# Ordering the in-place weight sum and identity add on the Vector engine, in a seven-product residual LoRA kernel with hand-written semaphores

A Trainium2 kernel in raw Bass, reviewed for correctness before it was run.

## The reference

~~~python
import numpy as np
import jax
import jax.numpy as jnp
def _softmax(x, axis=-1):
    return jax.nn.softmax(x, axis=axis)
def _gelu(x):
    return jax.nn.gelu(x, approximate=True)
def _silu(x):
    return jax.nn.silu(x)
def _sigmoid(x):
    return jax.nn.sigmoid(x)
def _layernorm(x, axis=-1, eps=1e-05):
    m = jnp.mean(x, axis=axis, keepdims=True)
    v = jnp.var(x, axis=axis, keepdims=True)
    return (x - m) / jnp.sqrt(v + eps)
def _scatter_add(tgt, idx, src, axis=0):
    return tgt.at[idx].add(src)
def _segment_sum(src, seg, n):
    return jax.ops.segment_sum(src, seg, n)
kernel_name = 'mk_cond_resid_d2_seqx_r2_60581c'
def setup_inputs(seed: int=0):
    np.random.seed(seed)
    _w = jnp.asarray
    def _rec_inputs():
        import jax
        import jax.numpy as jnp
        _rk = jax.random.key(seed)
        x = -7.109e-05 + 0.9999 * jax.random.normal(jax.random.fold_in(_rk, 1), (8, 512, 2048), jnp.float32)
        _lenS = 512 - jax.random.randint(jax.random.fold_in(_rk, 7), (8,), 0, max(1, 512 // 4) + 1, jnp.int32)
        _lenS2 = 512 - jax.random.randint(jax.random.fold_in(_rk, 8), (8,), 0, max(1, 512 // 4) + 1, jnp.int32)
        itok_B_4_50 = jax.random.randint(jax.random.fold_in(_rk, 11), (8,), 4, 51, jnp.int32)
        itok_B_0_23 = jax.random.randint(jax.random.fold_in(_rk, 12), (8,), 0, 24, jnp.int32)
        return (x, itok_B_4_50, itok_B_0_23)
    x, itok_B_4_50, itok_B_0_23 = _rec_inputs()
    def _L0_cond_setup():
        import jax, jax.numpy as jnp
        import numpy as np
        RANK = 16
        ALPHA = 16.0
        SCALING = ALPHA / RANK
        key = jax.random.key(seed)
        k1, k2, k3, k4 = jax.random.split(key, 4)
        batch, n_tok, d_in, d_out, n_adapters, rank = (8, 1024, 2048, 2048, 64, RANK)
        x = jax.random.normal(k1, (batch, n_tok, d_in), dtype=jnp.float32)
        A = jax.random.normal(k2, (n_adapters, d_out, rank), dtype=jnp.float32) * 0.02
        B = jax.random.normal(k3, (n_adapters, rank, d_in), dtype=jnp.float32)
        adapter_ids = jax.random.randint(k4, (batch,), 0, n_adapters, dtype=jnp.int32)
        return {'x': x, 'A': A, 'B': B, 'adapter_ids': adapter_ids}
    _L0_cond_all = _L0_cond_setup()
    _L0_cond_in = {k: v for k, v in _L0_cond_all.items() if k in ('A', 'B')}
    del _L0_cond_all
    def _L1_cond_setup():
        import jax, jax.numpy as jnp
        import numpy as np
        R = 16
        ALPHA = 32
        SCALING = ALPHA / R
        SLOTS = 32
        IN_F = 2048
        OUT_F = 2048
        B, T = (8, 512)
        key = jax.random.key(seed)
        k1, k2, k3, k4, k5, k6 = jax.random.split(key, 6)
        x = jax.random.normal(k1, (B, T, IN_F), dtype=jnp.float32)
        adapter_mapping = jax.random.randint(k2, (B,), 0, SLOTS, dtype=jnp.int32)
        W = jax.random.normal(k3, (OUT_F, IN_F), dtype=jnp.float32) * 0.02
        b = jax.random.normal(k4, (OUT_F,), dtype=jnp.float32) * 0.02
        lora_As = jax.random.normal(k5, (SLOTS, IN_F, R), dtype=jnp.float32) * 0.02
        lora_Bs = jax.random.normal(k6, (SLOTS, R, OUT_F), dtype=jnp.float32) * 0.02
        return {'x': x, 'adapter_mapping': adapter_mapping, 'W': W, 'b': b, 'lora_As': lora_As, 'lora_Bs': lora_Bs}
    _L1_cond_all = _L1_cond_setup()
    _L1_cond_in = {k: v for k, v in _L1_cond_all.items() if k in ('W', 'b', 'lora_As', 'lora_Bs')}
    del _L1_cond_all
    return {'x': x, 'itok_B_4_50': itok_B_4_50, 'itok_B_0_23': itok_B_0_23, 'L0_cond_A': _L0_cond_in['A'], 'L0_cond_B': _L0_cond_in['B'], 'L1_cond_W': _L1_cond_in['W'], 'L1_cond_b': _L1_cond_in['b'], 'L1_cond_lora_As': _L1_cond_in['lora_As'], 'L1_cond_lora_Bs': _L1_cond_in['lora_Bs']}
def reference(x, itok_B_4_50, itok_B_0_23, L0_cond_A, L0_cond_B, L1_cond_W, L1_cond_b, L1_cond_lora_As, L1_cond_lora_Bs):
    import jax
    import jax.numpy as jnp
    def _L0_cond_ref(x, A, B, adapter_ids):
        import jax, jax.numpy as jnp
        import numpy as np
        RANK = 16
        ALPHA = 16.0
        SCALING = ALPHA / RANK
        B_req = B[adapter_ids]
        A_req = A[adapter_ids]
        Bx = jnp.einsum('bni,bri->bnr', x, B_req)
        out = jnp.einsum('bnr,bor->bno', Bx, A_req)
        return out * SCALING
    def _L1_cond_ref(x, adapter_mapping, W, b, lora_As, lora_Bs):
        import jax, jax.numpy as jnp
        import numpy as np
        R = 16
        ALPHA = 32
        SCALING = ALPHA / R
        SLOTS = 32
        IN_F = 2048
        OUT_F = 2048
        B, T = (8, 512)
        base_out = jnp.einsum('bti,oi->bto', x, W) + b
        A = lora_As[adapter_mapping]
        Bm = lora_Bs[adapter_mapping]
        lora_h = jnp.einsum('bti,bir->btr', x, A)
        lora_out = jnp.einsum('btr,bro->bto', lora_h, Bm)
        return base_out + lora_out * SCALING
    x = x + _L0_cond_ref(x, L0_cond_A, L0_cond_B, itok_B_4_50)
    x = x + _L1_cond_ref(x, itok_B_0_23, L1_cond_W, L1_cond_b, L1_cond_lora_As, L1_cond_lora_Bs)
    return x
_drawn_inputs = setup_inputs
def setup_inputs(seed=0):
    import zlib
    import numpy as np
    out = dict(_drawn_inputs(seed))
    spreads = {}
    factors = {'L1_cond_b': 8.0}
    for name, (base, spread) in spreads.items():
        noise = np.random.default_rng([zlib.crc32(name.encode()), seed]).standard_normal(out[name].shape)
        drawn = base * np.exp(spread * noise) if base else spread * noise
        out[name] = jnp.asarray(drawn.astype(out[name].dtype))
    for name, factor in factors.items():
        out[name] = (out[name] * factor).astype(out[name].dtype)
    return out
~~~

## The kernel before

This version failed with a data race:

~~~text
RaceCondition: Single-core race (core 0)
READ(w_one0) without proper synchronization with prior op WRITE(w_one0) which is DVE instruction #1, but this READ is only synchronized with DVE instructions through #0.
Prior Instruction I-11404 : DVE TensorTensor wait:S[w_two_loaded0]>=16 out=[dt.float32@w_one0_set:[[1024, 128], [1, 1024]]] in=[dt.float32@w_one0_set:[[1024, 128], [1, 1024]], dt.float32@w_two0_set:[[1024, 128], [1, 1024]]] op=AluOpType.subtract  update:S[w_summed]++1
Current Instruction I-11406 : DVE TensorScalarPtr wait:S[identity_loaded]>=16 out=[dt.float32@w_one0_set:[[1024, 128], [1, 128]]] in=[dt.float32@identity_sb_set:[[128, 128], [1, 128]], -1, dt.float32@w_one0_set:[[1024, 128], [1, 128]]] op0=AluOpType.mult reverse0=False op1=AluOpType.add reverse1=False apply_transpose=False is_tensor_scalar_addr=False is_scalar_tensor_tensor=True is_tensor_tensor_scan=False negate_second_output=False  update:S[w_made]++1
~~~

~~~python
from contextlib import ExitStack
import concourse.bass as bass
from concourse import mybir
F32 = mybir.dt.float32
F32R = mybir.dt.float32r
I32 = mybir.dt.int32
ALU = mybir.AluOpType
ACT = mybir.ActivationFunctionType
P = 128
NB = 8
T = 512
D = 2048
C = D // P
R = 16
SCALE1 = 32.0 / R
DMA = 16
GROUPS = NB // 2
PRODUCTS = 7
H = C // 2
CH = H // 2
PER_GROUP = PRODUCTS * H
STEPS = GROUPS * PER_GROUP
W_BLOCKS = [((1, 0), (0, 0)), ((0, 0), (1, 1)), ((0, 0), (0, 1)), ((0, 0), None),
            ((0, 1), (1, 1)), ((1, 1), None), ((1, 0), (1, 1))]
W_SIGN = [ALU.subtract, ALU.add, ALU.add, None, ALU.subtract, None, ALU.add]
W_IDENTITY = [-1.0, 2.0, 1.0, 1.0, -1.0, 1.0, 1.0]
COPIED = [0, 1, 4]
RELEASED = [1, 2, 3, 4, 5, 6]
SUMMED = [0, 1, 2, 4, 6]
KEPT_IN = {0: 1, 1: 1, 2: 1, 4: 0, 6: 0}
STAGED = [1, 2, 3, 5, 6]
STREAMED = [2, 3, 5, 6]
RANKED = [3, 4, 5, 6]
W_ONES, W_TWOS, W_PARTS = 3, 2, 2
X_PARTS = 6
BANKS = 4
X_LOAD_AT = (0, 1, 3, 5)
X_SUM_AT = (2, 4, 5, 6)
X_SPLIT_AT = (2, 4, 7, 7)
def split_at(p):
    return X_SPLIT_AT if p > 1 else (4, 5, 7, 7)
IMAGE = 32
def where(s):
    g, rest = divmod(s, PER_GROUP)
    return (g, *divmod(rest, H))
def turn(n):
    return 2 * (n // 2) + 1 - n % 2
def background(s):
    if s >= STEPS:
        return []
    g, i, o = where(s)
    if g:
        places = (0, 2, 4, 5)
        return [IMAGE + 16 * g + 4 * i + places.index(o)] if i < 4 and o in places else []
    if 4 <= s <= 16:
        counts = (2, 2, 2, 3, 2, 3, 2, 3, 2, 3, 3, 2, 3)
        first = sum(counts[:s - 4])
        return list(range(first, first + counts[s - 4]))
    if 19 <= s <= 22:
        return [IMAGE + 2 * (s - 19), IMAGE + 2 * (s - 19) + 1]
    return [IMAGE + 8 + s - 24] if 24 <= s <= 31 else []
def chunk(z):
    return (None, z) if z < IMAGE else (turn((z - IMAGE) // 8), (z - IMAGE) % 8)
def streamed(z):
    n, k = chunk(z)
    return n is None or (k < 4) == (n % 2 == 1)
STEP_OF = {z: s for s in range(STEPS) for z in background(s)}
STREAM = {z: y for y, z in enumerate(z for z in sorted(STEP_OF) if streamed(z))}
CHUNK_OF_STREAM = {y: z for z, y in STREAM.items()}
def raw_slot(y):
    return y % 3 if y < IMAGE else y % 2
def raw_loads(y):
    return sum(raw_slot(u) == raw_slot(y) for u in range(y + 1))
def raw_before(y):
    return max((u for u in range(y) if raw_slot(u) == raw_slot(y)), default=None)
FIRST = {STEP_OF[IMAGE + 8 * turn(n)]: n for n in range(NB)}
LAST = {STEP_OF[IMAGE + 8 * turn(n) + 7]: n for n in range(NB)}
IMAGE_LAST = {STEP_OF[8 * j + 7]: j for j in range(4)}
RANK_SPLIT = {(2, 7): 3, (4, 0): 4, (5, 0): 5, (6, 0): 6}
def has_sum(s):
    g, i, o = where(s)
    return s >= 0 and i in SUMMED and g <= KEPT_IN[i]
def is_made(s):
    return s >= 0 and (has_sum(s) or where(s)[1] not in SUMMED)
def made_before(s):
    return sum(is_made(t) for t in range(s))
def copied_before(s):
    return sum(where(t)[1] in COPIED for t in range(s))
def released_before(s):
    return sum(where(t)[1] in RELEASED for t in range(s))
def keeps_sum(s):
    return has_sum(s) and where(s)[0] == KEPT_IN[where(s)[1]]
def sums_before(s):
    return sum(has_sum(t) for t in range(s))
SUM_STEPS = [s for s in range(STEPS) if has_sum(s)]
def kept_in_slot(s):
    return sum(keeps_sum(t) for t in range(s % W_ONES, s + 1, W_ONES))
def rank_number(g, i):
    return len(RANKED) * g + RANKED.index(i)
def staged_number(p, r):
    g, i = divmod(p, PRODUCTS)
    return CH * (len(STAGED) * g + STAGED.index(i)) + r
def loads_in_slot(p, r):
    g, i = divmod(p, PRODUCTS)
    return 2 * (len(STREAMED) * g + STREAMED.index(i)) + r // 2
def last_staged(p, r):
    q = CH * p + r - 2
    while q // CH % PRODUCTS not in STAGED:
        q -= CH
    return q
def build(nc, x, ids0, ids1, a0_down, b0, w, w_rows, bias, a1, b1, identity, mask, w_sums, images, out):
    with ExitStack() as ctx:
        def sb(name, shape, dt, stack=ctx):
            return stack.enter_context(nc.sbuf_tensor(name, shape, dt))
        def bank(name):
            return ctx.enter_context(nc.psum_tensor(name, [P, T], F32))
        def sem(name):
            return ctx.enter_context(nc.semaphore(name))
        resident = [sb(f"resident{k}", [P, H, T], F32) for k in range(2)]
        x_stage = [sb(f"x_stage{k}", [P, 2, T], F32) for k in range(2)]
        w_one = [sb(f"w_one{k}", [P, H, P], F32) for k in range(W_ONES)]
        w_two = [sb(f"w_two{k}", [P, H, P], F32) for k in range(W_TWOS)]
        w_hi = [sb(f"w_hi{k}", [P, H, P], F32R) for k in range(W_PARTS)]
        w_lo = [sb(f"w_lo{k}", [P, H, P], F32R) for k in range(W_PARTS)]
        bg_raw = [sb(f"bg_raw{k}", [P, 2, T], F32) for k in range(2)]
        bg_hi = [sb(f"bg_hi{k}", [P, 2, T], F32R) for k in range(2)]
        bg_lo = [sb(f"bg_lo{k}", [P, 2, T], F32R) for k in range(2)]
        down_raw = [sb(f"down_raw{k}", [P, C, R], F32) for k in range(2)]
        sums = [sb(f"sums{k}", [P, H, T], F32) for k in range(3)]
        x_hi = [sb(f"x_hi{k}", [P, 2, T], F32R) for k in range(4)]
        x_lo = [sb(f"x_lo{k}", [P, 2, T], F32R) for k in range(4)]
        with ExitStack() as early:
            a1_raw = sb("a1_raw", [P, NB, C, R], F32, early)
            a0_raw = sb("a0_raw", [P, NB, C, R], F32, early)
            a0_hi = sb("a0_hi", [P, C, NB, R], F32R, early)
            a0_lo = sb("a0_lo", [P, C, NB, R], F32R, early)
            b1_rows = sb("b1_rows", [P, T], F32, early)
            across = sb("across", [P, P], F32, early)
            bg_raw.append(sb("bg_raw2", [P, 2, T], F32, early))
        for k in (4, 5):
            x_hi.append(sb(f"x_hi{k}", [P, 2, T], F32R))
            x_lo.append(sb(f"x_lo{k}", [P, 2, T], F32R))
        down = sb("down", [P, C, 4, 2, R], F32R)
        rank_raw = sb("rank_raw", [96, D // 2], F32)
        rank_w = sb("rank_w", [96, D // 2], F32R)
        rank_x = [sb(f"rank_x{k}", [96, T], F32R) for k in range(2)]
        rank_sum = sb("rank_sum", [2 * R, T], F32)
        sb("after_images", [P, P], F32)
        identity_sb = sb("identity_sb", [P, P], F32R)
        bias_sb = sb("bias_sb", [P, C], F32)
        ids_sb = sb("ids_sb", [1, 2, NB], I32)
        image = b1_rows
        mask_sb = sums[1][:, 0, 0:P]
        a1_cols = sums[1][:, CH:H, :].rearrange("p o t -> p (o t)")
        acc = [bank(f"acc{k}") for k in range(BANKS)]
        down_ps = bank("down_ps")
        image_ps = [bank(f"image_ps{k}") for k in range(2)]
        ids_loaded = sem("ids_loaded")
        bias_loaded = sem("bias_loaded")
        a0_loaded = sem("a0_loaded")
        a1_loaded = sem("a1_loaded")
        mask_loaded = sem("mask_loaded")
        b1_rows_loaded = sem("b1_rows_loaded")
        identity_loaded = sem("identity_loaded")
        a1_ready = sem("a1_ready")
        across_done = sem("across_done")
        across_ready = sem("across_ready")
        a0_hi_ready = sem("a0_hi_ready")
        a0_ready = sem("a0_ready")
        image_done = sem("image_done")
        image_ready = sem("image_ready")
        image_stored = sem("image_stored")
        w_one_loaded = [sem(f"w_one_loaded{k}") for k in range(W_ONES)]
        w_two_loaded = [sem(f"w_two_loaded{k}") for k in range(W_TWOS)]
        w_summed = sem("w_summed")
        w_made = sem("w_made")
        w_kept = [sem(f"w_kept{k}") for k in range(W_ONES)]
        w_hi_ready = sem("w_hi_ready")
        w_ready = sem("w_ready")
        resident_loaded = [[sem(f"resident_loaded{k}_{r}") for r in range(CH)] for k in range(2)]
        x_loaded = [sem(f"x_loaded{k}") for k in range(2)]
        x_summed = sem("x_summed")
        x_hi_ready = sem("x_hi_ready")
        x_ready = sem("x_ready")
        x_used = sem("x_used")
        step_done = sem("step_done")
        copied = sem("copied")
        first_added = sem("first_added")
        bank_free = sem("bank_free")
        out_stored = [sem(f"out_stored{o}") for o in range(H)]
        bg_loaded = [sem(f"bg_loaded{k}") for k in range(3)]
        bg_hi_ready = sem("bg_hi_ready")
        bg_ready = sem("bg_ready")
        bg_used = sem("bg_used")
        down_loaded = sem("down_loaded")
        down_hi_ready = sem("down_hi_ready")
        down_ready = sem("down_ready")
        down_copied = sem("down_copied")
        down_added = sem("down_added")
        rank_x_hi_ready = sem("rank_x_hi_ready")
        rank_x_ready = sem("rank_x_ready")
        rank_loaded = sem("rank_loaded")
        rank_hi_ready = sem("rank_hi_ready")
        rank_ready = sem("rank_ready")
        rank_done = sem("rank_done")
        block = ctx.enter_context(nc.Block())
        def f32(ap):
            return ap.bitcast(F32)
        def x_chunk(n, k, r):
            return x[n][:, H * k + 2 * r:H * k + 2 * r + 2, :]
        def x_source(p, r):
            i = p % PRODUCTS
            if i in STAGED:
                return x_stage[r % 2][:, :, :]
            return resident[1 if i == 0 else 0][:, 2 * r:2 * r + 2, :]
        def bg_source(z):
            n, k = chunk(z)
            if streamed(z):
                return bg_raw[raw_slot(STREAM[z])][:, :, :]
            return resident[n % 2][:, 2 * (k % 4):2 * (k % 4) + 2, :]
        def rank_side(i):
            return (0 if i in (5, 6) else 1), (1 if i in (4, 5) else 0)
        @block.sync
        def _(sp):
            def load_w(s):
                g, i, o = where(s)
                one, two = W_BLOCKS[i]
                if s >= W_ONES:
                    sp.wait_ge(w_ready, s - W_ONES + 1)
                    if keeps_sum(s - W_ONES):
                        sp.wait_ge(w_kept[s % W_ONES], DMA * kept_in_slot(s - W_ONES))
                if two and not has_sum(s):
                    made = PER_GROUP * KEPT_IN[i] + s % PER_GROUP
                    sp.wait_ge(w_kept[made % W_ONES], DMA * kept_in_slot(made))
                    source = w_sums[SUMMED.index(i), o]
                else:
                    source = w[H * one[1] + o][:, H * one[0]:H * (one[0] + 1), :]
                sp.dma_start(w_one[s % W_ONES][:, :, :], source).then_inc(w_one_loaded[s % W_ONES], DMA)
                if has_sum(s):
                    k = sums_before(s)
                    if k >= W_TWOS:
                        sp.wait_ge(w_summed, k - W_TWOS + 1)
                    sp.dma_start(w_two[k % W_TWOS][:, :, :], w[H * two[1] + o][:, H * two[0]:H * (two[0] + 1), :])\
                      .then_inc(w_two_loaded[k % W_TWOS], DMA)
            def keep_sum(s):
                if keeps_sum(s):
                    sp.wait_ge(w_made, made_before(s) + 1)
                    sp.dma_start(w_sums[SUMMED.index(where(s)[1]), where(s)[2]], w_one[s % W_ONES][:, :, :])\
                      .then_inc(w_kept[s % W_ONES], DMA)
            def load_resident(g, k, r):
                if g:
                    sp.wait_ge(x_summed, staged_number(PRODUCTS * (g - 1) + 5 + k, r) + 1)
                sp.dma_start(resident[k][:, 2 * r:2 * r + 2, :], x_chunk(2 * g + k, k, r))\
                  .then_inc(resident_loaded[k][r], DMA)
            def load_x(p, r):
                g, i = divmod(p, PRODUCTS)
                if i not in STREAMED:
                    return
                sp.wait_ge(x_ready, last_staged(p, r) + 1)
                source = x_chunk(2 * g + 1, 0, r) if i < 4 else x_chunk(2 * g, 1, r)
                sp.dma_start(x_stage[r % 2][:, :, :], source).then_inc(x_loaded[r % 2], DMA)
            def load_bg(z):
                if not streamed(z):
                    return
                y = STREAM[z]
                if raw_before(y) is not None:
                    sp.wait_ge(bg_ready, CHUNK_OF_STREAM[raw_before(y)] + 1)
                n, k = chunk(z)
                source = w_rows[k // 8][:, 2 * (k % 8):2 * (k % 8) + 2, :] if n is None \
                    else x_chunk(n, 1 - n % 2, k % 4)
                k = raw_slot(y)
                sp.dma_start(bg_raw[k][:, :, :], source).then_inc(bg_loaded[k], DMA)
            def store(s):
                g, i, o = where(s)
                if i not in RANKED:
                    return
                side, half = rank_side(i)
                k = rank_number(g, i)
                sp.wait_ge(bank_free, released_before(s) + 1)
                if k:
                    sp.wait_ge(out_stored[o], DMA * k)
                sp.dma_start(out[C * (2 * g + side) + H * half + o], sums[(2, 1, 2, 0)[i - 3]][:, o, :])\
                  .then_inc(out_stored[o], DMA)
            def adapter(n, table):
                a = sp.value_load(ids_sb[0:1, 1, n:n + 1], min_val=0, max_val=table.shape[0] - 1)
                return table[bass.ds(a, 1)]
            load_w(0)
            for r in range(CH):
                load_resident(0, 1, r)
            load_w(1)
            load_w(2)
            for r in range(2):
                load_resident(0, 0, r)
            for s in range(STEPS):
                g, i, o = where(s)
                p = PRODUCTS * g + i
                keep_sum(s + 1)
                if s + W_ONES < STEPS:
                    load_w(s + W_ONES)
                if s == 0:
                    for r in (2, 3):
                        load_resident(0, 0, r)
                    sp.wait_ge(ids_loaded, 2 * DMA)
                if s in (0, 1):
                    for n in range(4 * s, 4 * s + 4):
                        sp.dma_start(a1_raw[:, n, :, :], adapter(n, a1).rearrange("u p c r -> (u p) c r"))\
                          .then_inc(a1_loaded, DMA)
                if s == 3:
                    sp.dma_start(mask_sb, mask).then_inc(mask_loaded, DMA)
                    sp.dma_start(bias_sb[:, :], bias).then_inc(bias_loaded, DMA)
                if o in X_LOAD_AT and p + 1 < PRODUCTS * GROUPS:
                    load_x(p + 1, X_LOAD_AT.index(o))
                if g + 1 < GROUPS and i == 5 and o < CH:
                    load_resident(g + 1, 0, o)
                if g + 1 < GROUPS and i == 6 and o < 2:
                    load_resident(g + 1, 1, 2 * o)
                    load_resident(g + 1, 1, 2 * o + 1)
                if s >= 2:
                    store(s - 2)
                for z in background(s + 2):
                    if z < IMAGE:
                        load_bg(z)
                for z in background(s + 3):
                    if z >= IMAGE:
                        load_bg(z)
            for s in (STEPS - 2, STEPS - 1):
                store(s)
            for o in range(H):
                sp.wait_ge(out_stored[o], DMA * 4 * GROUPS)
        @block.gpsimd
        def _(pool):
            def adapter(layer, n, table):
                a = pool.value_load(ids_sb[0:1, layer, n:n + 1], min_val=0, max_val=table.shape[0] - 1)
                return table[bass.ds(a, 1)]
            def load_down(n):
                if turn(n):
                    pool.wait_ge(down_ready, turn(n))
                pool.dma_start(down_raw[0][:, :, :], adapter(0, n, b0).rearrange("u p c r -> (u p) c r"))\
                    .then_inc(down_loaded, DMA)
                pool.dma_start(down_raw[1][:, :, :], adapter(1, n, a1).rearrange("u p c r -> (u p) c r"))\
                    .then_inc(down_loaded, DMA)
            def load_rank(g, i):
                side, half = rank_side(i)
                n, cols = 2 * g + side, slice(D // 2 * half, D // 2 * (half + 1))
                if rank_number(g, i):
                    pool.wait_ge(rank_ready, rank_number(g, i))
                pool.wait_ge(image_stored, DMA * 4)
                up = adapter(1, n, b1).rearrange("u r d -> (u r) d")[:, cols]
                for row in range(0, 96, 2 * R):
                    pool.dma_start(rank_raw[row:row + R, :], images[R * n:R * (n + 1), cols])\
                        .then_inc(rank_loaded, DMA)
                    pool.dma_start(rank_raw[row + R:row + 2 * R, :], up).then_inc(rank_loaded, DMA)
            def load_rows(j):
                cols = slice(T * j, T * (j + 1))
                if j:
                    keep_image(j - 1)
                    pool.wait_ge(image_stored, DMA * j)
                for n in range(NB):
                    pool.dma_start(b1_rows[R * n:R * (n + 1), :], adapter(1, n, b1).rearrange("u r d -> (u r) d")[:, cols])\
                        .then_inc(b1_rows_loaded, DMA)
            def keep_image(j):
                pool.wait_ge(image_ready, j + 1)
                pool.dma_start(images[:, T * j:T * (j + 1)], image[:, :]).then_inc(image_stored, DMA)
            pool.dma_start(ids_sb[:, 0, :], ids0).then_inc(ids_loaded, DMA)
            pool.dma_start(ids_sb[:, 1, :], ids1).then_inc(ids_loaded, DMA)
            pool.dma_start(identity_sb[:, :], identity).then_inc(identity_loaded, DMA)
            pool.wait_ge(ids_loaded, 2 * DMA)
            for n in range(NB):
                pool.dma_start(a0_raw[:, n, :, :], adapter(0, n, a0_down).rearrange("u p c r -> (u p) c r"))\
                    .then_inc(a0_loaded, DMA)
            for j in range(4):
                load_rows(j)
            for s in range(STEPS):
                g, i, o = where(s)
                if s + 4 in FIRST:
                    load_down(FIRST[s + 4])
                if s - 2 in IMAGE_LAST and IMAGE_LAST[s - 2] == 3:
                    keep_image(3)
                if i + 1 in RANKED and o == 3:
                    load_rank(g, i + 1)
        @block.tensor
        def _(pe):
            def multiply_chunk(z):
                pe.wait_ge(bg_ready, z + 1)
                n, k = chunk(z)
                hi, lo = bg_hi[z % 2], bg_lo[z % 2]
                if n is None:
                    j, k = divmod(k, 8)
                    ps = image_ps[j % 2]
                    if k == 0 and j >= 2:
                        pe.wait_ge(image_ready, j - 1)
                    if z == 0:
                        pe.wait_ge(a0_ready, 1)
                    for u in range(2):
                        c = 2 * k + u
                        wa = [t[:, c, :, :].rearrange("p n r -> p (n r)") for t in (a0_hi, a0_lo)]
                        pe.matmul(ps[:, :], wa[0], hi[:, u, :], start=(c == 0), stop=False)
                        pe.matmul(ps[:, :], wa[1], hi[:, u, :], start=False, stop=False)
                        if c // BANKS == j:
                            part = ps[:, P * (c % BANKS):P * (c % BANKS + 1)]
                            pe.matmul(part, wa[0], identity_sb[:, :], start=False, stop=False)
                            pe.matmul(part, wa[1], identity_sb[:, :], start=False, stop=False)
                        mm = pe.matmul(ps[:, :], wa[0], lo[:, u, :], start=False, stop=False)
                    mm.then_inc(bg_used, 1)
                    return
                if k == 0:
                    pe.wait_ge(down_ready, turn(n) + 1)
                    if turn(n):
                        pe.wait_ge(down_added, turn(n))
                for u in range(2):
                    c = 2 * k + u
                    weights = down[:, c, :, :, :].rearrange("p h l r -> p (h l r)")
                    pe.matmul(down_ps[:, :], weights, hi[:, u, :], start=(c == 0), stop=False)
                    mm = pe.matmul(down_ps[:, :], weights, lo[:, u, :], start=False, stop=(c == C - 1))
                mm.then_inc(bg_used, 1)
            def end_image(j):
                pe.wait_ge(across_ready, 1)
                pe.wait_ge(b1_rows_loaded, NB * DMA * (j + 1))
                pe.matmul(image_ps[j % 2][:, :], across[:, :], b1_rows[:, :],
                          start=False, stop=True).then_inc(image_done, 1)
            def add_rank(s):
                g, i, o = where(s)
                if i not in RANKED:
                    return
                side, half = rank_side(i)
                if o == 0:
                    pe.wait_ge(rank_ready, rank_number(g, i) + 1)
                    pe.wait_ge(rank_x_ready, turn(2 * g + side) + 1)
                if i == 4:
                    pe.wait_ge(copied, copied_before(s) + 1)
                elif i != 6:
                    pe.wait_ge(first_added, 16 * g + 8 * (i // 5) + o + 1)
                pe.matmul(acc[s % BANKS][:, :], rank_w[:, P * o:P * (o + 1)], rank_x[side][:, :],
                          start=False, stop=True, skip_group_check=True).then_inc(rank_done, 1)
            def step(s):
                g, i, o = where(s)
                p = PRODUCTS * g + i
                ps, ws = acc[s % BANKS], s % W_PARTS
                zs = background(s)
                if s >= BANKS:
                    before = where(s - BANKS)[1]
                    if before in (0, 1):
                        pe.wait_ge(copied, copied_before(s - BANKS) + 1)
                    if before in RELEASED:
                        pe.wait_ge(bank_free, released_before(s - BANKS) + 1)
                pe.wait_ge(w_ready, s + 1)
                for c in range(H):
                    q = CH * p + c // 2
                    if o == 0 and c % 2 == 0:
                        pe.wait_ge(x_ready, q + 1)
                    hi, lo = x_hi[q % X_PARTS][:, c % 2, :], x_lo[q % X_PARTS][:, c % 2, :]
                    pe.matmul(ps[:, :], w_hi[ws][:, c, :], hi, start=(c == 0), stop=False)
                    pe.matmul(ps[:, :], w_hi[ws][:, c, :], lo, start=False, stop=False)
                    mm = pe.matmul(ps[:, :], w_lo[ws][:, c, :], hi, start=False, stop=(c == H - 1))
                    if o == H - 1 and c in (1, 3):
                        mm.then_inc(x_used, 1)
                    if c == H - 1:
                        mm.then_inc(step_done, 1)
                    if c == 1 and len(zs) > 0:
                        multiply_chunk(zs[0])
                    if c == 3 and s >= 1:
                        add_rank(s - 1)
                    if c == 5 and len(zs) > 1:
                        multiply_chunk(zs[1])
                    if c == 6 and len(zs) > 2:
                        multiply_chunk(zs[2])
                    if c == 6 and s - 1 in IMAGE_LAST:
                        end_image(IMAGE_LAST[s - 1])
            for s in range(5):
                step(s)
            pe.wait_ge(a0_loaded, NB * DMA)
            pe.wait_ge(a1_ready, 1)
            for c in range(C):
                mm = pe.matmul(down_ps[:, 0:P], a1_cols[:, P * c:P * (c + 1)], a0_raw[:, :, c, :], start=(c == 0), stop=(c == C - 1))
            mm.then_inc(across_done, 1)
            for s in range(5, STEPS):
                step(s)
            add_rank(STEPS - 1)
        @block.scalar
        def _(act):
            def split_w(s):
                g, i, o = where(s)
                if is_made(s):
                    act.wait_ge(w_made, made_before(s) + 1)
                else:
                    act.wait_ge(w_one_loaded[s % W_ONES], DMA * (s // W_ONES + 1))
                if s >= W_PARTS:
                    act.wait_ge(step_done, s - W_PARTS + 1)
                act.activation(w_hi[s % W_PARTS][:, :, :], w_one[s % W_ONES][:, :, :], ACT.Copy).then_inc(w_hi_ready, 1)
            def split_x(p, r):
                i, q = p % PRODUCTS, CH * p + r
                if i in STAGED:
                    act.wait_ge(x_summed, staged_number(p, r) + 1)
                else:
                    act.wait_ge(resident_loaded[1 if i == 0 else 0][r], DMA * (p // PRODUCTS + 1))
                if q >= X_PARTS:
                    before, part = divmod(q - X_PARTS, CH)
                    if part < 2:
                        act.wait_ge(x_used, 2 * before + part + 1)
                    else:
                        act.wait_ge(step_done, H * (before + 1))
                if q == 4:
                    act.wait_ge(a1_ready, 1)
                if q == 5:
                    act.wait_ge(across_done, 1)
                    act.wait_ge(a0_ready, 1)
                act.activation(x_hi[q % X_PARTS][:, :, :], x_source(p, r), ACT.Copy).then_inc(x_hi_ready, 1)
            def copy(s):
                g, i, o = where(s)
                if i not in COPIED:
                    return
                act.wait_ge(step_done, s + 1)
                stored = 4 * g + (-1, -2, None, None, 1)[i]
                if stored > 0:
                    act.wait_ge(out_stored[o], DMA * stored)
                act.activation(sums[1 if i == 1 else 2][:, o, :], acc[s % BANKS][:, :], ACT.Copy).then_inc(copied, 1)
            def split_bg(z):
                n, k = chunk(z)
                if streamed(z):
                    y = STREAM[z]
                    act.wait_ge(bg_loaded[raw_slot(y)], DMA * raw_loads(y))
                else:
                    act.wait_ge(resident_loaded[n % 2][k % 4], DMA * (n // 2 + 1))
                if z >= 2:
                    act.wait_ge(bg_used, z - 1)
                act.activation(bg_hi[z % 2][:, :, :], bg_source(z), ACT.Copy).then_inc(bg_hi_ready, 1)
            def split_down(n):
                act.wait_ge(down_loaded, 2 * DMA * (turn(n) + 1))
                if turn(n):
                    act.wait_ge(down_added, turn(n))
                else:
                    act.wait_ge(bg_used, IMAGE)
                act.activation(down[:, :, 0, 0, :], down_raw[0][:, :, :], ACT.Copy)
                act.activation(down[:, :, 0, 1, :], down_raw[1][:, :, :], ACT.Copy, scale=SCALE1).then_inc(down_hi_ready, 1)
            def copy_down(n):
                act.wait_ge(bg_used, IMAGE + 8 * (turn(n) + 1))
                if turn(n) == 0:
                    act.wait_ge(image_stored, 4 * DMA)
                else:
                    act.wait_ge(rank_x_ready, turn(n))
                act.activation(rank_sum[:, :], down_ps[2 * R:4 * R, :], ACT.Copy).then_inc(down_copied, 1)
            def split_rank_x(n):
                act.wait_ge(down_added, turn(n) + 1)
                if n >= 2:
                    act.wait_ge(rank_done, 32 * (n // 2) - (0 if n % 2 == 0 else 16))
                act.activation(rank_x[n % 2][0:2 * R, :], rank_sum[:, :], ACT.Copy)
                act.activation(rank_x[n % 2][2 * R:4 * R, :], rank_sum[:, :], ACT.Copy).then_inc(rank_x_hi_ready, 1)
            def split_rank(g, i):
                m = rank_number(g, i)
                act.wait_ge(rank_loaded, 6 * DMA * (m + 1))
                if m:
                    act.wait_ge(rank_done, H * m)
                act.activation(rank_w[:, :], rank_raw[:, :], ACT.Copy).then_inc(rank_hi_ready, 1)
            split_w(0)
            for r in range(CH):
                split_x(0, r)
            split_w(1)
            for s in range(STEPS):
                g, i, o = where(s)
                p = PRODUCTS * g + i
                if 1 <= s < STEPS - 1:
                    split_w(s + 1)
                if s >= 1:
                    copy(s - 1)
                if s == 1:
                    act.wait_ge(a0_loaded, NB * DMA)
                    act.activation(a0_hi[:, :, :, :], a0_raw[:, :, :, :].rearrange("p n c r -> p c n r"), ACT.Copy)\
                       .then_inc(a0_hi_ready, 1)
                if s == 2:
                    act.wait_ge(a1_loaded, NB * DMA)
                    act.activation(a1_cols.rearrange("p (c n r) -> p c n r", c=C, n=NB),
                                   a1_raw[:, :, :, :].rearrange("p n c r -> p c n r"), ACT.Copy).then_inc(a1_ready, 1)
                if o in split_at(p + 1)[:2] and p + 1 < PRODUCTS * GROUPS:
                    split_x(p + 1, split_at(p + 1).index(o))
                if s - 1 in LAST:
                    copy_down(LAST[s - 1])
                if s:
                    for z in background(s + 1):
                        split_bg(z)
                if s - 1 in LAST:
                    split_rank_x(LAST[s - 1])
                if s + 1 in FIRST:
                    split_down(FIRST[s + 1])
                if (i, o) in RANK_SPLIT:
                    split_rank(g, RANK_SPLIT[i, o])
                if o == X_SPLIT_AT[2] and p + 1 < PRODUCTS * GROUPS:
                    split_x(p + 1, 2)
                    split_x(p + 1, 3)
        @block.vector
        def _(dve):
            def make_w(s):
                if s >= STEPS or not is_made(s):
                    return
                g, i, o = where(s)
                one = w_one[s % W_ONES]
                dve.wait_ge(w_one_loaded[s % W_ONES], DMA * (s // W_ONES + 1))
                if has_sum(s):
                    k = sums_before(s)
                    dve.wait_ge(w_two_loaded[k % W_TWOS], DMA * (k // W_TWOS + 1))
                    dve.tensor_tensor(one[:, :, :], one[:, :, :], w_two[k % W_TWOS][:, :, :], W_SIGN[i])\
                       .then_inc(w_summed, 1)
                if s == 0:
                    dve.wait_ge(identity_loaded, DMA)
                dve.scalar_tensor_tensor(out=one[:, o, :], in0=f32(identity_sb[:, :]), scalar=W_IDENTITY[i],
                                         in1=one[:, o, :], op0=ALU.mult, op1=ALU.add).then_inc(w_made, 1)
            def split_w(s):
                dve.wait_ge(w_hi_ready, s + 1)
                dve.tensor_tensor(w_lo[s % W_PARTS][:, :, :], w_one[s % W_ONES][:, :, :],
                                  f32(w_hi[s % W_PARTS][:, :, :]), ALU.subtract).then_inc(w_ready, 1)
            def sum_x(p, r):
                g, i = divmod(p, PRODUCTS)
                if i not in STAGED:
                    return
                stage, cs = x_stage[r % 2][:, :, :], slice(2 * r, 2 * r + 2)
                if i == 1:
                    for k in range(2):
                        dve.wait_ge(resident_loaded[k][r], DMA * (g + 1))
                    if last_staged(p, r) >= 0:
                        dve.wait_ge(x_ready, last_staged(p, r) + 1)
                    dve.tensor_tensor(stage, resident[0][:, cs, :], resident[1][:, cs, :], ALU.add).then_inc(x_summed, 1)
                    return
                dve.wait_ge(x_loaded[r % 2], DMA * (loads_in_slot(p, r) + 1))
                dve.tensor_tensor(stage, stage, resident[1 if i in (3, 6) else 0][:, cs, :],
                                  ALU.subtract if i in (2, 6) else ALU.add).then_inc(x_summed, 1)
            def split_x(p, r):
                q = CH * p + r
                dve.wait_ge(x_hi_ready, q + 1)
                dve.tensor_tensor(x_lo[q % X_PARTS][:, :, :], x_source(p, r),
                                  f32(x_hi[q % X_PARTS][:, :, :]), ALU.subtract).then_inc(x_ready, 1)
            def split_bg(z):
                dve.wait_ge(bg_hi_ready, z + 1)
                dve.tensor_tensor(bg_lo[z % 2][:, :, :], bg_source(z), f32(bg_hi[z % 2][:, :, :]), ALU.subtract)\
                   .then_inc(bg_ready, 1)
            def add(s):
                g, i, o = where(s)
                ps = acc[s % BANKS][:, :]
                a0, b1, mid = (t[:, o, :] for t in sums)
                if i in (1, 2, 3, 5):
                    dve.wait_ge(step_done, s + 1)
                if i == 1:
                    dve.wait_ge(copied, copied_before(s - H) + 1)
                    if g:
                        dve.wait_ge(out_stored[o], DMA * 4 * g)
                    dve.tensor_tensor(a0, mid, ps, ALU.add).then_inc(bank_free, 1)
                if i == 2:
                    dve.wait_ge(copied, copied_before(s - H) + 1)
                    dve.tensor_tensor(b1, b1, ps, ALU.add).then_inc(bank_free, 1)
                if i == 3:
                    dve.tensor_tensor(b1, b1, ps, ALU.subtract).then_inc(first_added, 1)
                if i == 5:
                    dve.wait_ge(copied, copied_before(s - H) + 1)
                    dve.tensor_tensor(a0, a0, ps, ALU.subtract).then_inc(first_added, 1)
            def complete(s):
                g, i, o = where(s)
                if i not in RANKED:
                    return
                tile, f = sums[(2, 1, 2, 0)[i - 3]][:, o, :], H * rank_side(i)[1] + o
                if rank_number(g, i) == 0 and o == 0:
                    dve.wait_ge(bias_loaded, DMA)
                dve.wait_ge(rank_done, H * rank_number(g, i) + o + 1)
                dve.scalar_tensor_tensor(out=tile, in0=acc[s % BANKS][:, :], scalar=bias_sb[:, f:f + 1], in1=tile,
                                         op0=ALU.add, op1=ALU.add).then_inc(bank_free, 1)
            def split_down(n):
                dve.wait_ge(down_hi_ready, turn(n) + 1)
                dve.tensor_tensor(down[:, :, 1, 0, :], down_raw[0][:, :, :], f32(down[:, :, 0, 0, :]), ALU.subtract)
                dve.scalar_tensor_tensor(out=down[:, :, 1, 1, :], in0=down_raw[1][:, :, :], scalar=SCALE1,
                                         in1=f32(down[:, :, 0, 1, :]), op0=ALU.mult, op1=ALU.subtract)\
                   .then_inc(down_ready, 1)
            def add_down(n):
                dve.wait_ge(down_copied, turn(n) + 1)
                dve.tensor_tensor(rank_sum[:, :], down_ps[0:2 * R, :], rank_sum[:, :], ALU.add).then_inc(down_added, 1)
            def split_rank_x(n):
                dve.wait_ge(rank_x_hi_ready, turn(n) + 1)
                dve.tensor_tensor(rank_x[n % 2][4 * R:6 * R, :], rank_sum[:, :], f32(rank_x[n % 2][0:2 * R, :]),
                                  ALU.subtract).then_inc(rank_x_ready, 1)
            def split_rank(g, i):
                dve.wait_ge(rank_hi_ready, rank_number(g, i) + 1)
                lo = rank_w[2 * R:4 * R, :]
                dve.tensor_tensor(lo, rank_raw[2 * R:4 * R, :], f32(lo), ALU.subtract).then_inc(rank_ready, 1)
            make_w(0)
            split_w(0)
            for r in range(CH):
                split_x(0, r)
            make_w(1)
            split_w(1)
            make_w(2)
            for s in range(STEPS):
                g, i, o = where(s)
                p = PRODUCTS * g + i
                if s >= 1:
                    add(s - 1)
                if 1 <= s < STEPS - 1:
                    split_w(s + 1)
                if p + 1 < PRODUCTS * GROUPS:
                    if o in X_SUM_AT:
                        sum_x(p + 1, X_SUM_AT.index(o))
                    if o in split_at(p + 1)[:2]:
                        split_x(p + 1, split_at(p + 1).index(o))
                if s - 1 in LAST:
                    add_down(LAST[s - 1])
                if s:
                    make_w(s + 2)
                    for z in background(s + 1):
                        split_bg(z)
                if s == 1:
                    dve.wait_ge(a0_hi_ready, 1)
                    dve.tensor_tensor(a0_lo[:, :, :, :], a0_raw[:, :, :, :].rearrange("p n c r -> p c n r"),
                                      f32(a0_hi[:, :, :, :]), ALU.subtract).then_inc(a0_ready, 1)
                if s >= 1:
                    complete(s - 1)
                if s == 5:
                    dve.wait_ge(across_done, 1)
                    dve.wait_ge(mask_loaded, DMA)
                    dve.tensor_tensor(across[:, :], down_ps[:, 0:P], mask_sb, ALU.mult).then_inc(across_ready, 1)
                if s - 2 in IMAGE_LAST:
                    j = IMAGE_LAST[s - 2]
                    dve.wait_ge(image_done, j + 1)
                    dve.tensor_copy(image[:, :], image_ps[j % 2][:, :]).then_inc(image_ready, 1)
                if s - 1 in IMAGE_LAST and IMAGE_LAST[s - 1] == 3:
                    dve.wait_ge(bg_used, IMAGE)
                    dve.memset(f32(down[:, :, 2:4, :, :]), 0.0)
                if s - 1 in LAST:
                    split_rank_x(LAST[s - 1])
                if s + 1 in FIRST:
                    split_down(FIRST[s + 1])
                if (i, o) in RANK_SPLIT:
                    split_rank(g, RANK_SPLIT[i, o])
                if o == X_SPLIT_AT[2] and p + 1 < PRODUCTS * GROUPS:
                    split_x(p + 1, 2)
                    split_x(p + 1, 3)
            add(STEPS - 1)
            complete(STEPS - 1)
def kernel(x, itok_B_4_50, itok_B_0_23, L0_cond_A, L0_cond_B, L1_cond_W, L1_cond_b,
           L1_cond_lora_As, L1_cond_lora_Bs):
    import numpy as np
    import concourse.bacc as bacc
    from concourse.bass_utils import run_bass_kernel_spmd
    def laid(a, shape, order):
        return np.ascontiguousarray(np.asarray(a).reshape(shape).transpose(order))
    n0, n1 = L0_cond_A.shape[0], L1_cond_lora_As.shape[0]
    arrays = {
        "x": laid(x, (NB, T, C, P), (0, 3, 2, 1)),
        "ids0": laid(itok_B_4_50, (1, NB), (0, 1)),
        "ids1": laid(itok_B_0_23, (1, NB), (0, 1)),
        "a0_down": laid(L0_cond_A, (n0, C, P, R), (0, 2, 1, 3)),
        "b0": laid(L0_cond_B, (n0, R, C, P), (0, 3, 2, 1)),
        "w": laid(L1_cond_W, (C, P, C, P), (0, 3, 2, 1)),
        "w_rows": laid(L1_cond_W, (D // T, T, C, P), (0, 3, 2, 1)),
        "bias": laid(L1_cond_b, (C, P), (1, 0)),
        "a1": laid(L1_cond_lora_As, (n1, C, P, R), (0, 2, 1, 3)),
        "b1": laid(L1_cond_lora_Bs, (n1, R, D), (0, 1, 2)),
        "identity": np.eye(P, dtype=np.float32),
        "mask": np.kron(np.eye(NB), np.full((R, R), SCALE1)).astype(np.float32),
    }
    nc = bacc.Bacc("TRN2", target_bir_lowering=False, num_devices=1, dynamic_dma_scratch_size=1024)
    aps = [nc.dram_tensor(name, a.shape, mybir.dt.from_np(a.dtype), kind="ExternalInput").ap()
           for name, a in arrays.items()]
    w_sums = nc.dram_tensor("w_sums", (len(SUMMED), H, P, H, P), F32, kind="Internal").ap()
    images = nc.dram_tensor("images", (P, D), F32, kind="Internal").ap()
    out = nc.dram_tensor("out", (NB * C, P, T), F32, kind="ExternalOutput").ap()
    build(nc, *aps, w_sums, images, out)
    got = run_bass_kernel_spmd(nc, [arrays], core_ids=[0]).results[0]["out"]
    return np.ascontiguousarray(got.reshape(NB, C, P, T).transpose(0, 3, 1, 2)).reshape(NB, T, D)
~~~

## The change

The kernel folds both residual adapter layers into one product with W plus the identity and a rank-32 correction. The large product runs as seven half-size block products over split float32r operands. The Vector engine forms each weight combination in place in `w_one` and then adds a multiple of the identity to one chunk of the same tile. The change makes the second instruction wait on `w_summed`, the semaphore of the first, so that the identity add reads the finished sum.

~~~diff
--- before.py
+++ after.py
@@ -598,8 +598,9 @@
                     k = sums_before(s)
                     dve.wait_ge(w_two_loaded[k % W_TWOS], DMA * (k // W_TWOS + 1))
                     dve.tensor_tensor(one[:, :, :], one[:, :, :], w_two[k % W_TWOS][:, :, :], W_SIGN[i])\
                        .then_inc(w_summed, 1)
+                    dve.wait_ge(w_summed, k + 1)
                 if s == 0:
                     dve.wait_ge(identity_loaded, DMA)
                 dve.scalar_tensor_tensor(out=one[:, o, :], in0=f32(identity_sb[:, :]), scalar=W_IDENTITY[i],
                                          in1=one[:, o, :], op0=ALU.mult, op1=ALU.add).then_inc(w_made, 1)
~~~

## The check

The check is the build for the chip, then a run in the instruction-level simulator with its race detector on. The run must end, and the outputs must be finite and agree with the reference within bounds. The ways it can end:

A. it passes
B. a data race: two accesses to the same memory (SBUF, PSUM or DRAM) that nothing orders, a PSUM bank conflict among them
C. a semaphore race: a wait that different increments can meet, or an increment or clear that is not ordered with a wait and can change what the wait sees
D. deadlock or hang: instructions wait on each other for ever, whether the build finds the cycle, the simulator stops, or the run times out
E. NaN or inf turns up in an output or on the way
F. wrong values: finite, but they differ from the reference by more than the check allows
G. a read of memory that was never written or still holds another tile's data, or an access out of bounds
H. the build refuses the kernel: no space, an operand or instruction that the hardware rules do not allow, or a check of the builder such as low-precision accumulation
I. the chip stops the program with an error

## The review, before the run

**The changed place.** `make_w` writes all of `one` with `tensor_tensor`, and `scalar_tensor_tensor` then reads and rewrites `one[:, o, :]`. The VectorE page of the Trainium skill says that program order does not make a same-engine read-after-write safe.
- The new `dve.wait_ge(w_summed, k + 1)` uses `k = sums_before(s)`. Only this instruction increments `w_summed`, once per sum and in step order, so the value is exact.
- The increment is attached to an earlier instruction of the same queue, so the wait cannot block for ever.
- Steps without a sum (i = 3, 5) have only the DMA before the add, and `w_one_loaded` covers that.

**Other Vector read-after-writes.**
- `split_w` reads `w_one` after `w_hi_ready`, and Scalar waited on `w_made` first.
- `split_x` after `sum_x` is ordered through `x_summed` and `x_hi_ready`.
- `add` at i = 3 reads `b1` written at i = 2. It waits on `step_done`, and PE step (3,o) had waited on `bank_free` of four steps earlier, which is (2,o+4) or later.
- `complete` waits on `rank_done`. PE reached that after `first_added` or `copied`.
- `split_rank_x` reads `rank_sum` after `rank_x_hi_ready`, and Scalar waited on `down_added` first.

**Weight slots.** Reloading `w_one` waits on `w_ready` and, for kept sums, on `w_kept`. At most one keep per slot is in flight. `w_two` is reloaded after `w_summed >= k - 1`. Loads from `w_sums` wait on the matching `w_kept` count.

**Overlaid SBUF (39424 bytes of early tensors).**
- `x_hi[4]`/`x_lo[4]` lie on `a1_raw` and wait on `a1_ready`.
- `x_hi[5]`/`x_lo[5]` lie on `a0_raw` and wait on `across_done` and `a0_ready`.
- `down` lies on `a0_hi`. Both the Scalar writes and the memset wait on `bg_used >= 32`.
- `rank_raw`/`rank_w` lie on `a0_lo` and wait on all four image stores.
- `rank_x` and `rank_sum` lie on `b1_rows`, `across` and `bg_raw2`. `copy_down` waits on `image_stored`.
- `after_images` fills the last 512 bytes, so `identity_sb` starts past the region.
- `mask_sb` is overwritten at step 8's copy. By then Scalar has waited on `w_made` of step 10, which follows the Vector read in trip 5.

**Resident and staged x.** `load_resident` waits on `x_summed` of product 5 or 6. Those sums follow every direct, staged and background read of that half in Vector order.

**Deadlock.**
- Three-chunk background trips make Scalar trip s wait for PE step s+1. At s = 15, chunk 31 needs chunk 29, which PE multiplies at c = 1 of step 16. Only x part 0 is needed by then, and parts 2 and 3 follow later.
- Sync trip 17 waits for chunks 32 and 33, split in Vector trip 18. That trip's weight load is issued earlier in Sync trip 17.
- The image chain pool → PE → Vector → pool advances one j at a time, at PE steps 8, 11, 14 and 17.

**Values.**
- The block signs and x combinations are Strassen's, and `W_IDENTITY` matches the blocks (-1, 2, 1, 1, -1, 1, 1).
- Every float32r operand except `identity_sb`, which holds only 0 and 1, carries a low part, so precision is near fp32.
- All 96 rows of `rank_w` and `rank_x` and all four quarters of `down` are written before use.

**Least trusted place.** At i = 1, Scalar's `copy` and Vector's `add` both read `acc[s % BANKS]` after the same `step_done`, with nothing between them. Vector's `copied` wait is for the step eight earlier. It is read against read, so no data hazard exists, and PE waits on both `copied` and `bank_free` before reuse. The PSUM page says concurrent reads of one bank by two engines collide on the chip. A detector that models this would stop here.

A 0.77, B 0.11, C 0.01, D 0.03, E 0.01, F 0.04, G 0.01, H 0.01, I 0.01

Forecast: A

## The result

The version failed with a data race.

~~~text
PsumBankConflict: PSUM bank conflict (core 0): DVE READ(acc0) and the earlier Activation READ(acc0) both use PSUM bank 0, partitions 0-31, and nothing orders them: the earlier instruction is Activation instruction #44 and engine DVE is only synchronized with Activation instructions through #42. Two engines may not access one 2048-byte PSUM bank within the same 32-partition quadrant at the same time, reads included and whether or not their bytes overlap (here partitions 0-127 on Activation and 0-127 on DVE): the bank is one single-ported RAM per partition and the hardware does not arbitrate. On trn2 the NEFF runs to completion and NRT reports TRAINIUM_NC_ERROR_TYPE_PSUM_COLLISION (NRT_EXEC_COMPLETED_WITH_ERR, code 1004), a colliding read can return corrupted data and a colliding Activation or DVE write is mostly dropped; measured for every pairing of a PE write, an Activation read or write and a DVE read or write in one block, clean across quadrants and across banks. Order the two with a semaphore wait, or put them on different banks. (neuron-cc's scheduler fences such pairs, in a pass concourse does not run; Tile serializes the accesses to each PSUM bank.)
Prior Instruction I-9815 : ACT Activation wait:S[step_done]>=9 out=[dt.float32@sums1_set:[[4096, 128], [1, 512]]] in=[dt.float32@acc0_set:[[512, 128], [1, 512]], 0, 1, 0] func=ActivationFunctionType.Copy  update:S[copied]++1
Current Instruction I-11543 : DVE TensorTensor wait:S[copied]>=1 out=[dt.float32@sums0_set:[[4096, 128], [1, 512]]] in=[dt.float32@sums2_set:[[4096, 128], [1, 512]], dt.float32@acc0_set:[[512, 128], [1, 512]]] op=AluOpType.add  update:S[bank_free]++1
Prior Instruction Traceback:
  File 
~~~

## The repair

A later version passed the same check. Against the failing version:

~~~diff
--- before.py
+++ after.py
@@ -441,7 +441,7 @@
                     before = where(s - BANKS)[1]
                     if before in (0, 1):
                         pe.wait_ge(copied, copied_before(s - BANKS) + 1)
-                    if before in RELEASED:
+                    elif before in RELEASED:
                         pe.wait_ge(bank_free, released_before(s - BANKS) + 1)
                 pe.wait_ge(w_ready, s + 1)
                 for c in range(H):
@@ -509,7 +509,10 @@
                 g, i, o = where(s)
                 if i not in COPIED:
                     return
-                act.wait_ge(step_done, s + 1)
+                if i == 1:
+                    act.wait_ge(bank_free, released_before(s) + 1)
+                else:
+                    act.wait_ge(step_done, s + 1)
                 stored = 4 * g + (-1, -2, None, None, 1)[i]
                 if stored > 0:
                     act.wait_ge(out_stored[o], DMA * stored)
~~~

## Which parts matter

Each of these was run through the same check:

- only the part of the repair at lines 444 to 444 (from `if before in RELEASED:`) of the failing version: failed with a data race, as before
- only the part of the repair at lines 512 to 512 (from `act.wait_ge(step_done, s + 1)`) of the failing version: passed the check

## Why

**The fault.** At product i = 1, two engines read the same accumulator bank, and both are released by the same event. Scalar's `copy(s)` runs `act.wait_ge(step_done, s + 1)` and then reads `acc[s % BANKS][:, :]` into `sums[1]`. Vector's `add(s)` also runs `dve.wait_ge(step_done, s + 1)` and then reads the same `ps` in `dve.tensor_tensor(a0, mid, ps, ALU.add)`. No wait runs from one reader to the other.

**The arithmetic.** The first step with i = 1 is s = 8 (g = 0, o = 0), and its bank is `acc[8 % 4]`, which is `acc0`.
- Scalar waits for `step_done` to reach 9. This is the wait printed for the prior instruction, whose output is `sums1`.
- Vector waits for the same 9, then for `copied_before(s - H) + 1`. With H = 8 this is `copied_before(0) + 1 = 1`, the printed `wait:S[copied]>=1`.
- Steps 0 to 7 all have i = 0 and each adds one to `copied`, so the copy of step 8 is the ninth increment. A wait for 1 covers the copy of step 0, which filled `mid`. It says nothing of the copy of step 8.

The bytes read are the same and nobody writes, so this is no stale value. The checker objects because two engines may not use one bank and quadrant at once, reads included. PE waits on both `copied` and `bank_free` before it reuses the bank, but those waits order a later write and not the two readers.

The pattern holds for every step of i = 1, eight per group over four groups; the run stopped at the first. The other copied products lack it. At i = 0 Vector never reads the bank. At i = 4 PE waits for `copied_before(s) + 1` before the rank matmul, and Vector's `complete` waits for `rank_done`.

**The change under review.** The line `dve.wait_ge(w_summed, k + 1)` plays no part. The earlier `w_one0` message is no longer the one reported, and the lines that now fail were not touched by the change.

**The repair.** The part at line 512 decides it: alone it passed. For i = 1, Scalar now waits on `bank_free` at `released_before(s) + 1` in place of `step_done`. At s = 8 that value is 1, and the increment comes from Vector's own `add(8)`. Only Vector increments `bank_free`, in step order, so Scalar's read starts after Vector's has completed. The `step_done` wait is not lost, since Vector took it before its read. This is a real order between the reads and so a cure, at the price of running them one after the other.

The part at line 444, `if` to `elif`, failed alone with a data race, as before. It only drops PE's `bank_free` wait where `before`, the product of the step four earlier, is 1. Once Scalar's copy follows Vector's add, a sufficient `copied` already implies that release, so the dropped wait is redundant.

**Not settled.** The reverse order, with Vector waiting for `copied_before(s) + 1` before its read, is not run. How often the two reads would overlap in time is not shown.

## On a chip

Yes, it would do harm whenever the two reads overlap, and nothing prevents that, since one `step_done` value releases both. The PSUM page of the Trainium skill and the tool message say that a Scalar read and a Vector read of one bank and quadrant collide on trn2: the run ends with status 1004 and the readers can get wrong data. No chip run of this kernel is shown.

## The review in hindsight

The review found the cause and chose another letter. Its least trusted place is exactly the pair in the message, and it noted that the `copied` wait "is for the step eight earlier". It also cited the PSUM rule that concurrent reads of one bank by two engines collide.

The step that went wrong is leaning on "It is read against read, so no data hazard exists". This measured the pair by the rule for data, although the rule the review then cites is about access to the bank and counts reads. Its last sentence, "A detector that models this would stop here", left open whether the detector does so. The forecast then leaned to its not doing so, with 0.11 for a race, although the list under The check names a PSUM bank conflict under B.

The remark that PE waits on both `copied` and `bank_free` is true but closes a different suspicion, the later overwrite. The numbers at s = 8 were enough before any run: both readers wait for `step_done` 9, and `copied` 1 lies eight increments short of the copy in question. An unordered pair that breaks a stated hardware rule was an open suspicion, not a closed one.

The account of the changed line was right: the `w_summed` wait is exact and does its work.

## What to carry to other kernels

For each PSUM bank, list every access by PE, Scalar and Vector, and ask for a wait between each pair on different engines, even where both only read. Two readers released by the same semaphore value are not ordered with each other by it, and the writer's waits before reuse do not order them either. When a wait on the other reader's semaphore stands nearby, work out its value: here it covered a copy eight steps older. When a change cures one reported race, look through the untouched code for the next one.
